# A change to a kernel

A Trainium2 kernel in Tile for eight cores. Each change is traced through the code before it is run; then its result is given, and at the end why.

## The kernel

This version passes the check below. Parts that the changes do not touch are left out, as marked.

~~~python
import concourse.bass as bass
import concourse.tile as tile
from concourse import mybir
from concourse.libnrt import (
    PhysicalAddress,
    get_dma_mask_from_physical,
    logical_to_physical_core_id,
)
from concourse.kernels.custom_comms.operand import DstId, remote_transfer
dt = mybir.dt
AF = mybir.ActivationFunctionType
ALU = mybir.AluOpType
AX = mybir.AxisListType
F32, F32R, BF16, F16, I32 = dt.float32, dt.float32r, dt.bfloat16, dt.float16, dt.int32
NODE = 128
CHIP = [list(range(8))]
SHIFT = 70.0
TWO22 = 1.5 * 4194304.0
def input_shard_spec():
    b = ("core_a", "core_b")
    return {
        "L0_attn_x": (b, "hbm", None),
        "L0_c": (b, None),
        "L1_c": (b, None),
    }
def phys_ids(slot):
    return [logical_to_physical_core_id(lg, slot, trn_type="TRN2") for lg in range(NODE)]
def peer_of(arm, rank_of):
    phys = phys_ids(arm.node_id_4 & 1)
    me_l = phys.index(arm.pa.phys)
    me_r = me_l % 8
    to_r = rank_of(me_r)
    pd = phys[me_l - me_r + to_r]
    mask = get_dma_mask_from_physical(arm.pa.phys, pd)
    pa = PhysicalAddress.from_phys(pd)
    return me_r, DstId(rid=pa.rid, pnc=pa.pnc), mask
def p2p(tc, name, src, dst_of, rank_of, acquire, n_from, nsend=16):
    same = phys_ids(0) == phys_ids(1)
    with tc.collective(replica_groups=CHIP, shared_outs=[acquire], sems=1, stream=name) as cc:
        for arm in tc.SwitchCoreId([mybir.EngineType.Pool], n=NODE if same else 4 * NODE):
            me, to, mask = peer_of(arm, rank_of)
            eng = [e for e in range(16) if mask >> e & 1][:nsend]
            assert len(eng) == nsend, (me, mask)
            cc.remote_dma_fused([
                remote_transfer(
                    dst_ids=[to], dma_engine_mask=sum(1 << e for e in eng),
                    remote_sem=cc.sems[0].sem, src=src, dst=dst_of(me),
                )
            ])
            if n_from(me):
                cc.wait_inc(cc.sems[0], n_from(me) * nsend, acquire=[acquire])
def kernel(tc, ins, outs):
    nc = tc.nc
    V, S, G, T = nc.vector, nc.scalar, nc.gpsimd, nc.tensor
    out = outs[0]
    xin = ins["L0_attn_x"]
    PSUM = bass.MemoryType.PSUM
    NT = 8
    cp_cm = tc.tile_pool(name="const", bufs=1)
    cp = cp_cm.__enter__()
    l0_cm = tc.tile_pool(name="l0", bufs=1)
    l0 = l0_cm.__enter__()
    with tc.high_priority():
        warm = cp.tile([1, 1], F32, name="warm")
        V.memset(warm[:], 0.0)
        S.activation(warm[:], warm[:], AF.Tanh)
        idf = cp.tile([128, 128], F32, name="idf")
        V.memset(idf[:], 1.0)
        G.affine_select(out=idf[:], in_=idf[:], pattern=[[-1, 128]], compare_op=ALU.is_equal, fill=0.0, base=0, channel_multiplier=1)
        idb = cp.tile([128, 128], BF16, name="idb")
        V.tensor_copy(out=idb[:], in_=idf[:])
    xb = l0.tile([128, NT, 256], BF16, name="xb")
    for i in range(4):
        nc.sync.dma_start(out=xb[:, 2 * i:2 * i + 2, :], in_=xin[0, 256 * i:256 * (i + 1), :].rearrange("(t p) c -> p t c", p=128))
    c2 = l0.tile([2, 2, 128], BF16, name="c2")
    nc.scalar.dma_start(out=c2[0:2, 0, :], in_=ins["L0_c"][0, :].rearrange("(k p) -> k p", p=128))
    nc.scalar.dma_start(out=c2[0:2, 1, :], in_=ins["L1_c"][0, :].rearrange("(k p) -> k p", p=128))
    wm = [l0.tile([128, 2, 1536], BF16, name=f"wm{l}", tag="wm") for l in range(1)]
    for j in range(3):
        nc.scalar.dma_start(out=wm[0][:, :, 512 * j:512 * j + 512], in_=ins["L0_wmod"][:, 512 * j:512 * j + 512].rearrange("(k p) c -> p k c", p=128))
    wqk0 = l0.tile([128, 4, 256], BF16, name="wqk0")
    nc.gpsimd.dma_start(out=wqk0[:], in_=ins["L0_attn_W_qk"][:, :].rearrange("(t p) c -> p t c", p=128))
    brow = l0.tile([1, 2, 256], BF16, name="brow")
    nc.gpsimd.dma_start(out=brow[:, 0, :], in_=ins["L0_attn_b_qk"][256:512].unsqueeze(0))
    nc.gpsimd.dma_start(out=brow[:, 1, :], in_=ins["L0_attn_lepe_b"][:].unsqueeze(0))
    win = l0.tile([128, 2, 64], BF16, name="win")
    nc.gpsimd.dma_start(out=win[:], in_=ins["L0_ffn_Win"][:, :].rearrange("(k p) m -> p k m", p=128))
    rows = l0.tile([2, 128], BF16, name="rows")
    nc.gpsimd.dma_start(out=rows[:, :], in_=ins["L0_attn_b_qk"][0:256].rearrange("(k p) -> k p", p=128))
    lw = l0.tile([128, 2, 3], BF16, name="lw")
    nc.sync.dma_start(out=lw[:], in_=ins["L0_attn_lepe_w"][:, 0, :].rearrange("(k p) t -> p k t", p=128))
    r24 = l0.tile([24, 128], BF16, name="r24")
    for i, n in enumerate(("W1", "b1", "W2")):
        nc.sync.dma_start(out=r24[8 * i:8 * i + 8, :], in_=ins[f"L0_ffn_{n}"][:, :].rearrange("(j m) h -> j (m h)", m=8))
    w1d = l0.tile([128, 16], BF16, name="w1d")
    nc.sync.dma_start(out=w1d[0:64, :], in_=ins["L0_ffn_W1"][:, :])
    nc.sync.dma_start(out=w1d[64:128, :], in_=ins["L0_ffn_W1"][:, :])
    bin2 = l0.tile([128, 1], BF16, name="bin2")
    nc.sync.dma_start(out=bin2[0:64, :], in_=ins["L0_ffn_bin_"][:].rearrange("(p o) -> p o", o=1))
    nc.sync.dma_start(out=bin2[64:128, :], in_=ins["L0_ffn_bin_"][:].rearrange("(p o) -> p o", o=1))
    woutp = l0.tile([128, 256], BF16, name="woutp")
    b2p = l0.tile([128, 1], BF16, name="b2p")
# ... lines 103 to 113 left out
    def late_loads():
        w = l0.tile([128, 2, 1536], BF16, name="wm1", tag="wm")
        nc.scalar.dma_start(out=w[:], in_=ins["L1_wmod"][:, :].rearrange("(k p) c -> p k c", p=128))
        wm.append(w)
        for n in ("q", "k", "v", "p"):
            w = l0.tile([128, 2, 256], BF16, name=f"w{n}")
# ... lines 120 to 126 left out
    for n in ("gate", "up"):
        w = cp.tile([128, 6, 256], BF16, name=f"w{n}")
        V.memset(w[:, 5, :], 0.0)
        wgu.append(w)
    wdn = cp.tile([128, 2, 704], BF16, name="wdn")
    mask8 = cp.tile([128, 8], F32, name="mask8")
# ... lines 133 to 135 left out
    ones = cp.tile([128, 128], F32, name="ones")
    V.memset(ones[:], 1.0)
    sel = cp.tile([128, 4, 32], F32, name="sel")
    V.memset(sel[:], 1.0)
    G.affine_select(out=sel[:], in_=sel[:], pattern=[[-32, 4], [0, 32]], compare_op=ALU.is_equal, fill=0.0, base=-16, channel_multiplier=1)
    nlo = cp.tile([128, 1], F32, name="nlo")
    V.memset(nlo[:], -1.0)
    G.affine_select(out=nlo[:], in_=nlo[:], pattern=[[0, 1]], compare_op=ALU.is_ge, fill=0.0, base=-64, channel_multiplier=1)
    nshift = cp.tile([128, 1], F32, name="nshift")
    V.memset(nshift[:], -SHIFT)
    par = cp.tile([128, 8, 2], F32, name="par")
# ... lines 147 to 149 left out
    fl = cp.tile([128, 2], F32, name="fl")
    pid = nc.vector.partition_id()
    V.tensor_copy(out=fl[:], in_=par[:, bass.ds(pid, 1), :].rearrange("p a b -> p (a b)"))
    def rsqrt(out_ap, var_ap, pool, n):
        v = pool.tile([128, n], F32, name="rs_v")
        y = pool.tile([128, n], F32, name="rs_y")
        t = pool.tile([128, n], F32, name="rs_t")
        V.tensor_scalar(out=v[:], in0=var_ap, scalar1=1e-5, scalar2=None, op0=ALU.add)
        V.tensor_scalar(out=y[:].bitcast(I32), in0=v[:].bitcast(I32), scalar1=1, scalar2=None, op0=ALU.logical_shift_right)
        V.tensor_scalar(out=y[:].bitcast(I32), in0=y[:].bitcast(I32), scalar1=-1.0, scalar2=float(0x5F3759DF), op0=ALU.mult, op1=ALU.add)
        V.tensor_scalar(out=v[:], in0=v[:], scalar1=-0.5, scalar2=None, op0=ALU.mult)
        for it in range(3):
            V.tensor_tensor(out=t[:], in0=y[:], in1=y[:], op=ALU.mult)
            V.tensor_tensor(out=t[:], in0=t[:], in1=v[:], op=ALU.mult)
            V.scalar_tensor_tensor(out=out_ap if it == 2 else y[:], in0=t[:], scalar=1.5, in1=y[:], op0=ALU.add, op1=ALU.mult)
    def ln_params(views, pool, P=128):
        n = len(views)
        st = pool.tile([128, n, 6], F32, name="ln_st")
        mv = pool.tile([128, n, 2], F32, name="ln_mv")
        r = pool.tile([128, n], F32, name="ln_r")
        m = pool.tile([128, n], F32, name="ln_m")
        for i, x_ in enumerate(views):
            V.bn_stats(out=st[:, i, :], in_=x_)
            V.bn_aggr(out=mv[:, i, :], in_=st[:, i, :])
        rsqrt(r[:], mv[:, :, 1], pool, n)
        V.scalar_tensor_tensor(out=m[:], in0=mv[:, :, 0], scalar=-1.0, in1=r[:], op0=ALU.mult, op1=ALU.mult)
        return r, m
    def quant(pool, x_, o_, nb, post, aux=V):
        n = nb * 16
        xv = x_.rearrange("p (b k) -> p b k", k=16)
        am = pool.tile([128, nb], F32, name=f"q_am{nb}")
        V.tensor_reduce(out=am[:], in_=xv, axis=AX.X, op=ALU.max, apply_absolute_value=True)
        V.tensor_scalar(out=am[:], in0=am[:], scalar1=1.0 / 6.0, scalar2=1e-12, op0=ALU.mult, op1=ALU.max)
        inv = pool.tile([128, nb], F32, name=f"q_inv{nb}")
        V.reciprocal(out=inv[:], in_=am[:])
        xn = pool.tile([128, n], F32, name=f"q_xn{nb}", tag="q_xn", bufs=2)
        V.tensor_scalar(out=inv[:], in0=inv[:], scalar1=1.0 - 2.0 ** -23, scalar2=None, op0=ALU.mult)
        V.tensor_tensor(out=xn[:].rearrange("p (b k) -> p b k", k=16), in0=xv, in1=inv[:].unsqueeze(2).to_broadcast([128, nb, 16]), op=ALU.mult)
        mg = pool.tile([128, n], F32, name=f"q_mg{nb}", tag="q_mg", bufs=2)
        V.tensor_scalar(out=mg[:].bitcast(I32), in0=xn[:].bitcast(I32), scalar1=0x7F800000, scalar2=None, op0=ALU.bitwise_and)
        V.tensor_scalar(out=mg[:], in0=mg[:], scalar1=1.0, scalar2=TWO22, op0=ALU.max, op1=ALU.mult)
        aux.tensor_tensor(out=xn[:], in0=xn[:], in1=mg[:], op=ALU.add)
        aux.tensor_tensor(out=xn[:], in0=xn[:], in1=mg[:], op=ALU.subtract)
        if post != 1.0:
            V.tensor_scalar(out=am[:], in0=am[:], scalar1=post, scalar2=None, op0=ALU.mult)
        aux.tensor_tensor(out=o_.rearrange("p (b k) -> p b k", k=16), in0=xn[:].rearrange("p (b k) -> p b k", k=16), in1=am[:].unsqueeze(2).to_broadcast([128, nb, 16]), op=ALU.mult)
    def signclamp(pool, ap, n):
        a = pool.tile([128, n], F32, name=f"sc{n}")
        V.tensor_scalar(out=a[:], in0=ap, scalar1=-1.0, scalar2=None, op0=ALU.mult)
        V.tensor_tensor(out=a[:], in0=a[:], in1=ap, op=ALU.max)
        V.tensor_scalar(out=a[:], in0=a[:], scalar1=0.25, scalar2=None, op0=ALU.max)
        s = pool.tile([128, n], F32, name=f"ss{n}")
        V.tensor_scalar(out=s[:], in0=ap, scalar1=0.0, scalar2=2.0, op0=ALU.is_ge, op1=ALU.mult)
        V.scalar_tensor_tensor(out=ap, in0=s[:], scalar=-1.0, in1=a[:], op0=ALU.add, op1=ALU.mult)
    xres = cp.tile([128, NT, 256], F32, name="xres")
    KT = cp.tile([128, 4, 2048], F16, name="KT")
    VT = cp.tile([128, 16, 16, 17], F32, name="VT")
    G.memset(VT[:, :, :, 16:17], 1.0)
    modB = [(l0, cp)[l].tile([128, 6, 256], F32, name=f"modB{l}") for l in range(2)]
    WqP = l0.tile([128, 2, 16, 2, 16], BF16, name="WqP")
    WkP = l0.tile([128, 2, 16, 2, 16], BF16, name="WkP")
    WvT = l0.tile([128, 2, 256], BF16, name="WvT")
    WpT = cp.tile([128, 4, 256], F32, name="WpT")
    QA = cp.tile([128, 4, 1024], F16, name="QA")
    QB = cp.tile([128, 4, 1024], F16, name="QB")
    nlor = cp.tile([128, 1], F32, name="nlor")
    V.tensor_reduce(out=nlor[:], in_=idf[:].rearrange("p (r u d) -> p r u d", u=2, d=16)[:, :, 1, :], axis=AX.XY, op=ALU.add, negate=True)
    w2_cm = tc.tile_pool(name="wk", bufs=2)
    wk = w2_cm.__enter__()
    ps_cm = tc.tile_pool(name="ps", bufs=2, space=PSUM)
    ps = ps_cm.__enter__()
    modC = []
    def modulation(l):
        pc = ps.tile([128, 512], F32, name="pA")
        pcb = pc[:].bitcast(BF16)
        T.transpose(pcb[:, 0:2], c2[0:2, l, :], idb[0:2, 0:2])
        sc = wk.tile([128, 2], F32, name="sc")
        V.tensor_copy(out=sc[:], in_=pcb[:, 0:2])
        th = wk.tile([128, 2], F32, name="th")
        S.activation(th[:], sc[:], AF.Tanh, scale=0.5)
        V.tensor_scalar(out=th[:], in0=th[:], scalar1=1.0, scalar2=0.5, op0=ALU.add, op1=ALU.mult)
        V.tensor_tensor(out=sc[:], in0=sc[:], in1=th[:], op=ALU.mult)
        hl = wk.tile([128, 2, 2], BF16, name="hl")
        V.tensor_copy(out=hl[:, 0, :], in_=sc[:])
        V.tensor_tensor(out=hl[:, 1, :], in0=sc[:], in1=hl[:, 0, :], op=ALU.subtract)
        rep = wk.tile([128, 2, 2, 128], BF16, name="rep")
        V.tensor_copy(out=rep[:], in_=hl[:].unsqueeze(3).to_broadcast([128, 2, 2, 128]))
        for j in range(3):
            pm = ps.tile([128, 512], F32, name="pA")
# ... lines 239 to 248 left out
        mc = cp.tile([128, 6, 2], F32, name=f"modC{l}")
        pm = ps.tile([128, 512], F32, name="pA")
# ... lines 251 to 253 left out
        V.tensor_copy(out=mc[:].rearrange("p a b -> p (a b)"), in_=pm[:, 0:12])
        modC.append(mc)
    SA, CA, GA, SB, CB, GB = range(6)
    with tc.high_priority():
        modulation(0)
    def wtrans(dst_fn, src, nt, eng=None):
        for t in range(nt):
            for k in range(2):
                pw = ps.tile([128, 512], F32, name="pA")
                pwb = pw[:].bitcast(BF16)
                T.transpose(pwb[:, 0:128], src[:, t, 128 * k:128 * k + 128], idb[:])
                dst_fn(k, t, pwb[:, 0:128])
    WqkT = l0.tile([128, 2, 512], F32R, name="WqkT")
    wtrans(lambda k, t, p: V.tensor_copy(out=WqkT[:, k, 128 * t:128 * t + 128], in_=p), wqk0, 4)
    colC = cp.tile([128, 40], F32, name="colC")
    pr = ps.tile([128, 512], F32, name="pA")
    prb = pr[:].bitcast(BF16)
    T.transpose(prb[:, 0:2], rows[:], idb[0:2, 0:2])
    V.tensor_copy(out=colC[:, 0:2], in_=prb[:, 0:2])
    onesb = l0.tile([1, 128], BF16, name="onesb")
    V.memset(onesb[:], 1.0)
    onesr = l0.tile([1, 128], F32R, name="onesr")
    V.tensor_copy(out=onesr[:], in_=ones[0:1, :])
    lrow = l0.tile([1, 256], F32R, name="lrow")
    V.tensor_tensor(out=lrow[:], in0=brow[:, 1, :], in1=modB[0][0:1, GA, :], op=ALU.mult)
    lwf = l0.tile([128, 2, 3], F32, name="lwf")
    V.tensor_tensor(out=lwf[:], in0=lw[:], in1=modC[0][:, GA, :].unsqueeze(2).to_broadcast([128, 2, 3]), op=ALU.mult)
    cdg = l0.tile([128, 2, 3, 256], F32R, name="cdg")
# ... lines 282 to 285 left out
    hT = l0.tile([128, 2, 1026], F32R, name="hT")
    xnr = l0.tile([128, NT, 2, 130], F32, name="xnr")
    V.memset(xnr[:, :, :, 128:130], 1.0)
    r0, m0 = ln_params([xb[:, t, :] for t in range(NT)], wk)
    for t in range(NT):
        V.tensor_scalar(out=xnr[:, t, :, 0:128], in0=xb[:, t, :].rearrange("p (k c) -> p k c", k=2), scalar1=r0[:, t:t + 1], scalar2=m0[:, t:t + 1], op0=ALU.mult, op1=ALU.add)
    def to_chan(dst, src_of, t4, mc, sh, sc_, off):
        for k in range(2):
            pt = ps.tile([128, 512], F32, name="pA")
            for j in range(4):
                T.transpose(pt[:, 128 * j:128 * j + 128], src_of(4 * t4 + j, k), idf[:])
            last = S.activation(dst[:, k, off + 512 * t4:off + 512 * t4 + 512], pt[:], AF.Identity, scale=mc[:, sc_, k:k + 1], bias=mc[:, sh, k:k + 1])
    for t4 in range(2):
        to_chan(hT, lambda t, k: xnr[:, t, k, 0:128], t4, modC[0], SA, CA, 1)
    late_loads()
    kv_ps = [ps.tile([128, 512], F32, name=f"pkv{k}", bufs=1) for k in range(2)]
    for t in range(NT):
        pk = ps.tile([128, 512], F32, name="pA")
# ... lines 304 to 306 left out
        e = wk.tile([128, 256], F32, name="ke", tag="au2")
        em = wk.tile([128, 256], F32, name="kem", tag="au")
        V.tensor_scalar(out=em[:], in0=pk[:, 0:256], scalar1=0.0, scalar2=None, op0=ALU.min)
        S.activation(e[:], em[:], AF.Exp)
        kf = wk.tile([128, 256], F32, name="kf")
        V.scalar_tensor_tensor(out=kf[:], in0=pk[:, 0:256], scalar=0.0, in1=e[:], op0=ALU.max, op1=ALU.add)
        for k in range(2):
            T.matmul(kv_ps[k][:, 0:130], kf[:, 128 * k:128 * k + 128], xnr[:, t, k, :], start=(t == 0), stop=(t == NT - 1))
    snd = l0.tile([128, 2, 132], F32, name="snd")
    for k in range(2):
        V.tensor_copy(out=snd[:, k, 0:130], in_=kv_ps[k][:, 0:130])
        V.tensor_copy(out=snd[:, k, 130:131], in_=hT[:, k, 1024:1025].bitcast(F32))
        V.tensor_copy(out=snd[:, k, 131:132], in_=hT[:, k, 1:2].bitcast(F32))
    rcv = cp.tile([128, 2, 132], F32, name="rcv")
    V.memset(rcv[:], 0.0)
    p2p(tc, "kv", snd[:].rearrange("p a b -> p (a b)"), lambda me: rcv[:].rearrange("p a b -> p (a b)"), lambda r: r ^ 1, rcv[:].rearrange("p a b -> p (a b)"), lambda me: 1)
    qT = l0.tile([128, 2, 1024], F32R, name="qT")
    for t4 in range(2):
        for m in range(2):
            pq = ps.tile([128, 512], F32, name="pA")
            for k in range(2):
                T.matmul(pq[:], WqkT[:, k, 128 * m:128 * m + 128], hT[:, k, 1 + 512 * t4:513 + 512 * t4], start=(k == 0), stop=(k == 1))
            em = wk.tile([128, 512], F32, name="qem", bufs=2)
            V.tensor_scalar(out=em[:], in0=pq[:], scalar1=colC[:, m:m + 1], scalar2=0.0, op0=ALU.add, op1=ALU.min)
            e = wk.tile([128, 512], F32, name="qe", bufs=2)
            S.activation(e[:], em[:], AF.Exp)
            r = wk.tile([128, 512], F32, name="qr", bufs=2)
            V.tensor_scalar(out=r[:], in0=pq[:], scalar1=colC[:, m:m + 1], scalar2=0.0, op0=ALU.add, op1=ALU.max)
            V.tensor_tensor(out=qT[:, m, 512 * t4:512 * t4 + 512], in0=r[:], in1=e[:], op=ALU.add)
    pr = ps.tile([128, 512], F32, name="pA")
    prb = pr[:].bitcast(BF16)
    T.transpose(prb[:, 0:24], r24[:], idb[0:24, 0:24])
    V.tensor_copy(out=colC[:, 16:40], in_=prb[:, 0:24])
    winD = l0.tile([128, 2, 2, 64], F32, name="winD")
    V.tensor_copy(out=winD[:], in_=win[:].unsqueeze(2).to_broadcast([128, 2, 2, 64]))
    m64 = wk.tile([128, 64], F32, name="m64")
    V.tensor_tensor(out=m64[:], in0=idf[:, 0:64], in1=idf[:, 64:128], op=ALU.add)
    Wex = l0.tile([128, 64, 16], F32R, name="Wex")
    V.tensor_tensor(out=Wex[:], in0=m64[:].unsqueeze(2).to_broadcast([128, 64, 16]), in1=w1d[:].unsqueeze(1).to_broadcast([128, 64, 16]), op=ALU.mult)
    Wct = l0.tile([128, 8, 32], F32, name="Wct")
# ... lines 347 to 349 left out
        V.tensor_scalar(out=Wct[:, j, o:o + 8], in0=mask8[:], scalar1=colC[:, 32 + j:33 + j], scalar2=None, op0=ALU.mult)
    binf = l0.tile([128, 1], F32, name="binf")
    V.tensor_copy(out=binf[:], in_=bin2[:])
    b2f = l0.tile([128, 1], F32, name="b2f")
    V.tensor_copy(out=b2f[:], in_=b2p[:])
    WoG = l0.tile([128, 256], F32, name="WoG")
    V.tensor_tensor(out=WoG[:], in0=woutp[:], in1=modB[0][:, GB, :], op=ALU.mult)
    modulation(1)
    def dup(w):
        def f(k, t, p):
            V.tensor_copy(out=w[:, k, 8 * t:8 * t + 8, :, :], in_=p.rearrange("p (r d) -> p r d", d=16).unsqueeze(2).to_broadcast([128, 8, 2, 16]))
        return f
# ... lines 362 to 364 left out
    wpp = l0.tile([128, 2, 16, 32], BF16, name="wpp")
# ... lines 366 to 368 left out
        V.tensor_copy(out=wpp[:, t, :, 0:16], in_=wl1["p"][:, t, :].rearrange("p (r d) -> p r d", d=16))
    for t in range(2):
        for g in range(4):
            pw = ps.tile([128, 512], F32, name="pA")
            pwb = pw[:].bitcast(BF16)
            T.transpose(pwb[:, 0:128], wpp[:, t, 4 * g:4 * g + 4, :].rearrange("p a b -> p (a b)"), idb[:])
            V.tensor_tensor(out=WpT[:, g, 128 * t:128 * t + 128], in0=pwb[:, 0:128], in1=modB[1][:, GA, 128 * t:128 * t + 128], op=ALU.mult)
    kvs = l0.tile([128, 2, 130], F32, name="kvs")
    V.tensor_tensor(out=kvs[:], in0=snd[:, :, 0:130], in1=rcv[:, :, 0:130], op=ALU.add)
    for k in range(2):
        V.tensor_scalar(out=hT[:, k, 0:1], in0=rcv[:, k, 130:131], scalar1=fl[:, 0:1], scalar2=None, op0=ALU.mult)
        V.tensor_scalar(out=hT[:, k, 1025:1026], in0=rcv[:, k, 131:132], scalar1=fl[:, 1:2], scalar2=None, op0=ALU.mult)
    kvb = l0.tile([128, 2, 272], F32R, name="kvb")
    G.memset(kvb[:].bitcast(F32).rearrange("p a b -> p (a b)"), 0.0)
    for k in range(2):
        cs = slice(128 * k, 128 * k + 128)
        u = wk.tile([128, 128], F32, name="kvu")
        V.tensor_tensor(out=u[:], in0=kvs[:, k, 0:128], in1=modB[0][:, CA, cs], op=ALU.mult)
        u2 = wk.tile([128, 128], F32, name="kvu2")
        V.scalar_tensor_tensor(out=u2[:], in0=modB[0][:, SA, cs], scalar=kvs[:, k, 128:129], in1=u[:], op0=ALU.mult, op1=ALU.add)
        V.scalar_tensor_tensor(out=u[:], in0=u2[:], scalar=1.0 / 2048.0, in1=modB[0][:, GA, cs], op0=ALU.mult, op1=ALU.mult)
        V.tensor_tensor(out=kvb[:, k, cs].rearrange("p (a b) -> p a b", b=16), in0=u[:].rearrange("p (a b) -> p a b", b=16), in1=mask8[:].unsqueeze(2).to_broadcast([128, 8, 16]), op=ALU.mult)
        V.tensor_scalar(out=kvb[:, k, 256 + 8 * k:264 + 8 * k], in0=mask8[:], scalar1=kvs[:, k, 128:129], scalar2=1.0 / 2048.0, op0=ALU.mult, op1=ALU.mult)
    def l0_attn(t):
        pn = ps.tile([128, 512], F32, name="pA")
        pe = ps.tile([128, 512], F32, name="pB", bufs=3)
# ... lines 395 to 400 left out
        zr = wk.tile([128, 16], F32, name="zr")
        V.tensor_scalar(out=zr[:], in0=pn[:, 256:272], scalar1=1e-6, scalar2=None, op0=ALU.add)
        V.reciprocal(out=zr[:], in_=zr[:])
        u = wk.tile([128, 256], F32, name="au")
        V.tensor_tensor(out=u[:].rearrange("p (h d) -> p h d", d=16), in0=pn[:, 0:256].rearrange("p (h d) -> p h d", d=16), in1=zr[:].unsqueeze(2).to_broadcast([128, 16, 16]), op=ALU.mult)
        u2 = wk.tile([128, 256], F32, name="au2")
        V.tensor_tensor(out=u2[:], in0=xb[:, t, :], in1=pe[:, 0:256], op=ALU.add)
        (G if t < 4 else V).tensor_tensor(out=xres[:, t, :], in0=u[:], in1=u2[:], op=ALU.add)
    def norm_tiles(dstt, views, pool):
        r, m = ln_params(views, pool)
        for i, x_ in enumerate(views):
            V.tensor_scalar(out=dstt[:, i, 0:256], in0=x_, scalar1=r[:, i:i + 1], scalar2=m[:, i:i + 1], op0=ALU.mult, op1=ALU.add)
    fT = l0.tile([128, 2, 1024], F32, name="fT", tag="xnr")
    def norm4(t4):
        xn = wk.tile([128, 4, 256], F32, name="xn4", bufs=2)
        norm_tiles(xn, [xres[:, 4 * t4 + j, :] for j in range(4)], wk)
        return lambda t, k: xn[:, t % 4, 128 * k:128 * k + 128]
    def l0_ffn(t4):
        p_s = ps.tile([128, 512], F32, name="pA")
        for k in range(2):
            T.matmul(p_s[:], winD[:, k, :, :].rearrange("p a b -> p (a b)"), fT[:, k, 512 * t4:512 * t4 + 512], start=(k == 0), stop=(k == 1))
        s2 = wk.tile([128, 512], F32, name="s2", tag="qem", bufs=2)
        V.tensor_scalar(out=s2[:], in0=p_s[:], scalar1=binf[:, 0:1], scalar2=None, op0=ALU.add)
        shi = wk.tile([128, 512], F32R, name="shi", tag="qe", bufs=2)
        V.tensor_copy(out=shi[:], in_=s2[:])
        shl = wk.tile([128, 512], F32R, name="shl", tag="qr", bufs=2)
        V.scalar_tensor_tensor(out=shl[:], in0=shi[:].bitcast(F32), scalar=nlo[:, 0:1], in1=s2[:], op0=ALU.mult, op1=ALU.add)
        pg = ps.tile([128, 512], F32, name=f"pkv{t4}", bufs=1)
        hid = []
        for ji, j in enumerate((0, 2, 4, 6, 1, 3, 5, 7)):
            px = ps.tile([128, 512], F32, name="pB", bufs=3)
            T.matmul(px[:], Wex[:, 8 * j:8 * j + 8, :].rearrange("p a b -> p (a b)"), shl[:], start=True, stop=True)
            hd = wk.tile([128, 512], F32, name="hid", bufs=4)
            if ji % 2 == 0:
                S.activation(hd[:], px[:], AF.Relu, bias=colC[:, 24 + j:25 + j])
            else:
                V.tensor_scalar(out=hd[:], in0=px[:], scalar1=colC[:, 24 + j:25 + j], scalar2=0.0, op0=ALU.add, op1=ALU.max)
            c = j // 2
            T.matmul(pg[32 * c:32 * c + 32, :], Wct[:, j, :], hd[:], start=(j % 2 == 0), stop=(j % 2 == 1), tile_position=(0, 32 * c), skip_group_check=True)
        gs = wk.tile([128, 512], F32, name="gs", bufs=1)
        V.tensor_scalar(out=gs[:], in0=pg[:], scalar1=b2f[:, 0:1], scalar2=None, op0=ALU.add)
        for j in range(4):
            t = 4 * t4 + j
            po = ps.tile([128, 512], F32, name="pA")
            T.matmul(po[:, 0:256], gs[:, 128 * j:128 * j + 128], WoG[:], start=True, stop=True)
            V.tensor_tensor(out=xres[:, t, :], in0=xres[:, t, :], in1=po[:, 0:256], op=ALU.add)
    h1 = l0.tile([128, 2, 2, 2, 512], F16, name="h1", tag="hT")
    h1o = l0.tile([128, 2, 2, 2, 512], F16, name="h1o", tag="qT")
    G.memset(h1o[:].rearrange("p a b c d -> p (a b c d)"), 0.0)
    def flat(ap):
        return ap.rearrange("p a b c -> p (a b c)")
    def hilo_cols(dst, t4, src_of):
        for k in range(2):
            pt = ps.tile([128, 512], F32, name="pA")
            for j in range(4):
                T.transpose(pt[:, 128 * j:128 * j + 128], src_of(4 * t4 + j, k), idf[:])
            sc_, sh = modC[1][:, CA, k:k + 1], modC[1][:, SA, k:k + 1]
            hf = KT[:, 2 * t4 + k, 1024:2048].bitcast(F32)
            S.activation(hf, pt[:], AF.Identity, scale=sc_, bias=sh)
            S.activation(dst[:, t4, 0, k, :], pt[:], AF.Identity, scale=sc_, bias=sh)
            V.tensor_tensor(out=dst[:, t4, 1, k, :], in0=hf, in1=dst[:, t4, 0, k, :], op=ALU.subtract)
    def mm4(o, lhs_of, rhs_of):
        n = 0
        for e in range(2):
            for k in range(2):
                T.matmul(o, lhs_of(e, k), rhs_of(e, k), start=(n == 0), stop=(n == 3))
                n += 1
    def projq(t4):
        cs = slice(512 * t4, 512 * t4 + 512)
        for g in range(4):
            pq = ps.tile([128, 512], F32, name="pA")
            mm4(pq[:], lambda e, k: WqP[:, k, 4 * g:4 * g + 4, :, :].rearrange("p a b c -> p (a b c)"), lambda e, k: h1[:, t4, e, k, :])
            S.copy(out=QA[:, g, cs], in_=pq[:])
            V.tensor_tensor(out=QB[:, g, cs], in0=pq[:], in1=QA[:, g, cs], op=ALU.subtract)
    def projk(src, t4, off):
        cs = slice(off + 512 * t4, off + 512 * t4 + 512)
        for g in range(4):
            pq = ps.tile([128, 512], F32, name="pA")
            mm4(pq[:], lambda e, k: WkP[:, k, 4 * g:4 * g + 4, :, :].rearrange("p a b c -> p (a b c)"), lambda e, k: src[:, t4, e, k, :])
            khi = wk.tile([128, 512], F16, name="khi", tag="au2")
            (S.copy if g % 2 else V.tensor_copy)(out=khi[:], in_=pq[:])
            V.scalar_tensor_tensor(out=KT[:, g, cs], in0=khi[:], scalar=nlor[:, 0:1], in1=pq[:], op0=ALU.mult, op1=ALU.add)
    def projv(src, t, off):
        pv_ = ps.tile([128, 512], F32, name="pB", bufs=3)
        ts = slice(128 * (t % 4), 128 * (t % 4) + 128)
        mm4(pv_[:, 0:256], lambda e, k: src[:, t // 4, e, k, ts], lambda e, k: WvT[:, k, :])
        V.tensor_copy(out=VT[:, off + t, :, 0:16], in_=pv_[:, 0:256].rearrange("p (h d) -> p h d", d=16))
    for t in range(4):
# ... lines 489 to 515 left out
    CHUNKS = [(256 * i, 256) for i in range(4)]
    NQ = 256
    gp_cm = tc.tile_pool(name="gp", bufs=1)
    gp = gp_cm.__enter__()
    wgT = [gp.tile([128, 2, 704], F32R, name=f"wgT{i}") for i in range(2)]
    wdT = gp.tile([128, 6, 256], BF16, name="wdT")
    gath, oall = [], []
    for c, (q0, nq) in enumerate(CHUNKS):
        gt = gp.tile([128, 8, nq // 128, 256], BF16, name=f"gath{c}")
        gath.append(gt)
        oall.append(gp.tile([128, nq // 128, 256], BF16, name=f"oall{c}"))
    w3_cm = tc.tile_pool(name="w3", bufs=1)
    w3 = w3_cm.__enter__()
    def quant_weights(pM):
        for i in range(2):
            for t in range(0, 6, 2):
                q = w3.tile([128, 704], F32, name="wq")
                xf = w3.tile([128, 704], F32, name="th", bufs=2)
                G.tensor_copy(out=xf[:, 0:512], in_=wgu[i][:, t:t + 2, :].rearrange("p a b -> p (a b)"))
                quant(w3, xf[:, 0:512], q[:, 0:512], 32, 1.0)
                yield 2 if t or i else 5
                pw = pM.tile([128, 512], F32, name="pm")
                n = 256 if t < 4 else 192
                for k in range(2):
                    for u in range(2):
                        m = 128 if t + u < 5 else 64
                        T.transpose(pw[:, 256 * k + 128 * u:256 * k + 128 * u + m], q[0:m, 256 * u + 128 * k:256 * u + 128 * k + 128], idf[0:m, 0:m])
                V.tensor_copy(out=wgT[i][:, :, 128 * t:128 * t + n], in_=pw[:].rearrange("p (k c) -> p k c", k=2)[:, :, 0:n])
                yield 1
        for t in range(2):
            q = w3.tile([128, 704], F32, name="wq")
            xf = w3.tile([128, 704], F32, name="th", bufs=2)
            G.tensor_copy(out=xf[:], in_=wdn[:, t, :])
            quant(w3, xf[:], q[:], 44, 1.0)
            yield 4
            for j0 in range(0, 6, 3):
                pw = pM.tile([128, 512], F32, name="pm")
                for j in range(j0, j0 + 3):
                    n = 128 if j < 5 else 64
                    T.transpose(pw[0:n, 128 * (j - j0):128 * (j - j0) + 128], q[:, 128 * j:128 * j + n], idf[:])
                for j in range(j0, j0 + 3):
                    n = 128 if j < 5 else 64
                    V.tensor_tensor(out=wdT[0:n, j, 128 * t:128 * t + 128], in0=pw[0:n, 128 * (j - j0):128 * (j - j0) + 128], in1=modB[1][0:n, GB, 128 * t:128 * t + 128], op=ALU.mult)
                yield 2
    def outproj(c, j, pM):
        t = CHUNKS[c][0] // 128 + j
        po = pM.tile([128, 512], F32, name="pm")
        for g in range(4):
            T.matmul(po[:, 0:256], oT[c % 2][:, g, 128 * j:128 * j + 128], WpT[:, g, :], start=(g == 0), stop=(g == 3))
        V.tensor_tensor(out=xres[:, t, :], in0=xres[:, t, :], in1=po[:, 0:256], op=ALU.add)
    def ffn_norm(c, aff):
        t0 = CHUNKS[c][0] // 128
        r, m = ln_params([xres[:, t0 + j, :] for j in range(2)], w3)
        xqs = []
        for j in range(2):
            hb = w3.tile([128, 256], F32, name="hb", bufs=2)
            V.tensor_scalar(out=hb[:], in0=xres[:, t0 + j, :], scalar1=r[:, j:j + 1], scalar2=m[:, j:j + 1], op0=ALU.mult, op1=ALU.add)
            aff.tensor_tensor(out=hb[:], in0=hb[:], in1=modB[1][:, CB, :], op=ALU.mult)
            aff.tensor_tensor(out=hb[:], in0=hb[:], in1=modB[1][:, SB, :], op=ALU.add)
            xq = w3.tile([128, 256], F32, name="xq", bufs=2)
            quant(w3, hb[:], xq[:], 16, 1.0)
            xqs.append(xq)
        return xqs
    def ffn_xt(xq, pM, evac):
        xqT = w3.tile([128, 2, 128], F32R, name="xqT", bufs=2)
        pt = pM.tile([128, 512], F32, name="pm")
        for k in range(2):
            T.transpose(pt[:, 128 * k:128 * k + 128], xq[:, 128 * k:128 * k + 128], idf[:])
        evac(out=xqT[:].rearrange("p a b -> p (a b)"), in_=pt[:, 0:256])
        return xqT
    def ffn_gu(xqT, th, cs, pM):
        w = cs.stop - cs.start
        pg = pM.tile([128, 512], F32, name="pm")
        for i in range(2):
            for k in range(2):
                T.matmul(pg[:, 256 * i:256 * i + w], xqT[:, k, :], wgT[i][:, k, cs], start=(k == 0), stop=(k == 1), skip_group_check=True)
        S.activation(th[:, cs], pg[:, 0:w], AF.Tanh, scale=0.5)
        V.scalar_tensor_tensor(out=th[:, cs], in0=th[:, cs], scalar=1.0, in1=pg[:, 0:w], op0=ALU.add, op1=ALU.mult)
        V.scalar_tensor_tensor(out=th[:, cs], in0=th[:, cs], scalar=0.5, in1=pg[:, 256:256 + w], op0=ALU.mult, op1=ALU.mult)
    def ffn_ht(hq, pM, evac):
        pb = pM.tile([128, 512], F32, name="pm")
        pbb = pb[:].bitcast(BF16)
        hqT = w3.tile([128, 6, 128], BF16, name="hqT", bufs=2)
        for k in range(6):
            n = 128 if k < 5 else 64
            T.transpose(pbb[0:n, 128 * k:128 * k + 128], hq[:, 128 * k:128 * k + n], idb[:])
        evac(out=hqT[:, 0:5, :].rearrange("p a b -> p (a b)"), in_=pbb[:, 0:640])
        evac(out=hqT[0:64, 5, :], in_=pbb[0:64, 640:768])
        return hqT
    def ffn_down(c, j, hqT, pM):
        pd = pM.tile([128, 512], F32, name="pm")
        for k in range(6):
            n = 128 if k < 5 else 64
            T.matmul(pd[:, 0:256], hqT[0:n, k, :], wdT[0:n, k, :], start=(k == 0), stop=(k == 5))
        V.tensor_tensor(out=oall[c][:, j, :], in0=xres[:, CHUNKS[c][0] // 128 + j, :], in1=pd[:, 0:256], op=ALU.add)
    GU = [slice(0, 256), slice(256, 512), slice(512, 704)]
    def new_th():
        return w3.tile([128, 704], F32, name="th", bufs=2)
    def quant_h(th, aux=V):
        hq = w3.tile([128, 704], BF16, name="hq", bufs=2)
        quant(w3, th[:], hq[:], 44, 1.0, aux)
        return hq
    def exact_rows(c, pS, pM, eb):
        qlo = CHUNKS[c][0]
        Ss = [pS.tile([128, 1024], F32, name="Sp") for _ in range(2)]
        tp = pS.tile([128, 1024], F32, name="Sp")
        acc = pM.tile([128, 512], F32, name="pm")
        E = eb.tile([128, 1024], F32, name="E")
        ET = eb.tile([128, 1024], F32, name="E")
        kg = w3.tile([128, 1024], F32, name="kg")
        kg16 = kg[:].bitcast(F16)
        qg = w3.tile([128, 2, 128], F16, name="qg")
        for t in range(2):
            ot = w3.tile([128, 4, 4, 32], F32, name="otok")
            V.memset(ot[:].rearrange("p a b c -> p (a b c)"), 0.0)
            V.memset(ot[:, 0, 0, 16:17], 1.0)
            qs = slice(qlo + 128 * t, qlo + 128 * t + 128)
            with tc.For_i(0, 4) as g:
                V.tensor_copy(out=kg16, in_=KT[:, bass.ds(g, 1), :].rearrange("p a b -> p (a b)"))
                for qq in range(2):
                    V.tensor_copy(out=qg[:, qq, :], in_=(QA, QB)[qq][:, bass.ds(g, 1), qs].rearrange("p a b -> p (a b)"))
                for r in range(4):
                    rs = slice(32 * r, 32 * r + 32)
                    for kb in range(4):
                        for qq in range(2):
                            T.matmul(Ss[kb // 2][:, 512 * (kb % 2):512 * (kb % 2) + 512], qg[rs, qq, :], kg16[rs, 512 * kb:512 * kb + 512], start=(qq == 0), stop=(qq == 1), tile_position=(32 * r, 0), skip_group_check=True)
                    mx = w3.tile([128, 4], F32, name="fmx")
                    for f in range(2):
                        V.tensor_reduce(out=mx[:, f:f + 1], in_=Ss[f][:], axis=AX.X, op=ALU.max)
                    V.tensor_tensor(out=mx[:, 2:3], in0=mx[:, 0:1], in1=mx[:, 1:2], op=ALU.max)
                    V.tensor_scalar(out=mx[:, 3:4], in0=mx[:, 2:3], scalar1=-0.25, scalar2=None, op0=ALU.mult)
                    for f in range(2):
                        S.activation(E[:], Ss[f][:], AF.Exp, scale=0.25, bias=mx[:, 3:4])
                        for j in range(8):
                            T.transpose(tp[:, 128 * j:128 * j + 128], E[:, 128 * j:128 * j + 128], idf[:])
                        V.tensor_copy(out=ET[:], in_=tp[:])
                        for j in range(8):
                            kt = 8 * f + j
                            T.matmul(acc[:, 0:17], ET[:, 128 * j:128 * j + 128], VT[:, kt, bass.ds(4 * g + r, 1), :].rearrange("p a b -> p (a b)"), start=(kt == 0), stop=(kt == 15))
                    rr = w3.tile([128, 1], F32, name="frr")
                    V.reciprocal(out=rr[:], in_=acc[:, 16:17])
                    V.tensor_scalar(out=ot[:, bass.ds(g, 1), r, 0:16].rearrange("p a b -> p (a b)"), in0=acc[:, 0:16], scalar1=rr[:, 0:1], scalar2=None, op0=ALU.mult)
            for g in range(4):
                pt = acc
                T.transpose(pt[:, 0:128], ot[:, g, :, :].rearrange("p a b -> p (a b)"), idf[:])
                V.tensor_copy(out=oT[c % 2][:, g, 128 * t:128 * t + 128], in_=pt[:, 0:128])
    def check(c, pM):
        with tc.high_priority():
            k = chk[c % 2]
            bad = w3.tile([128, 3], F32, name="bad")
            V.tensor_reduce(out=bad[:, 0:1], in_=k[:, 0, :], axis=AX.X, op=ALU.max)
            V.tensor_reduce(out=bad[:, 1:2], in_=k[:, 1, :], axis=AX.X, op=ALU.min)
            V.tensor_scalar(out=bad[:, 0:1], in0=bad[:, 0:1], scalar1=1e30, scalar2=None, op0=ALU.is_gt)
            V.tensor_scalar(out=bad[:, 1:2], in0=bad[:, 1:2], scalar1=1e-35, scalar2=None, op0=ALU.is_lt)
            V.tensor_tensor(out=bad[:, 2:3], in0=bad[:, 0:1], in1=bad[:, 1:2], op=ALU.add)
            pf = pM.tile([128, 512], F32, name="pm")
            T.matmul(pf[0:1, 0:1], bad[:, 2:3], ones[:, 0:1], start=True, stop=True)
            flag = w3.tile([1, 1], I32, name="flag", bufs=2)
            V.tensor_copy(out=flag[:], in_=pf[0:1, 0:1])
        return flag
    def guard(c, flag):
        rv = nc.values_load(flag[0:1, 0:1], min_val=0, max_val=256)
        with tc.If(rv > 0):
            exact_rows(c, *pools)
    def ffn(c, pM, evac, aff):
        G.memset(gath[c][:], 0.0)
        if c < 3:
            flag = check(c, pM)
            yield 4
            guard(c, flag)
        for j in range(2):
            outproj(c, j, pM)
            yield 1
        xqs = ffn_norm(c, aff)
        yield 4
        tA = ffn_xt(xqs[0], pM, evac)
        yield 1
        thA = new_th()
        for i in range(2):
            ffn_gu(tA, thA, GU[i], pM)
            yield 2
        tB = ffn_xt(xqs[1], pM, evac)
        yield 1
        ffn_gu(tA, thA, GU[2], pM)
        yield 2
        hA = quant_h(thA)
        thB = new_th()
        for i in range(3):
            ffn_gu(tB, thB, GU[i], pM)
            yield 2
        hB = quant_h(thB)
        hTA = ffn_ht(hA, pM, evac)
        yield 1
        ffn_down(c, 0, hTA, pM)
        yield 3
        hTB = ffn_ht(hB, pM, evac)
        yield 1
        ffn_down(c, 1, hTB, pM)
        yield 1
        gather(c)
    def gather(c):
        q0, nq = CHUNKS[c]
        gt = gath[c]
        p2p(tc, f"out{c}", oall[c][:].rearrange("p a b -> p (a b)"), lambda me: gt[:, me, :, :].rearrange("p a b -> p (a b)"), lambda r: 0,
            gt[:].rearrange("p r a b -> p (r a b)"), lambda me: 8 if me == 0 else 0, nsend=8)
        ov = out[:, :, :].rearrange("b (h t p) c -> p b h t c", h=2, p=128)
        t0, nt = q0 // 128, nq // 128
        for r in range(8):
            nc.sync.dma_start(out=ov[:, r // 2, r % 2, t0:t0 + nt, :], in_=gt[:, r, :, :])
    oT = [w3.tile([128, 4, NQ], F32, name=f"oT{i}") for i in range(2)]
    chk = [w3.tile([128, 2, 4], F32, name=f"chk{i}") for i in range(2)]
    pools = []
    EPE, EACT = mybir.EngineType.PE, mybir.EngineType.Activation
    with tc.tile_pool(name="pS", bufs=3, space=PSUM) as pS, tc.tile_pool(name="pV", bufs=1, space=PSUM) as pV, \
            tc.tile_pool(name="pM", bufs=1, space=PSUM) as pM, tc.tile_pool(name="eb", bufs=6) as eb, \
            tc.manual_schedule(engines={EPE, EACT}):
        pools.extend([pS, pM, eb])
        PVt = pV.tile([128, 512], F32, name="PVt")
        V.memset(PVt[:], 0.0)
        def scores(c, g, kp):
            qs = slice(CHUNKS[c][0], CHUNKS[c][0] + NQ)
            Ss = [pS.tile([128, 1024], F32, name="Sp") for _ in range(2)]
            for i in range(2):
                kt = 2 * kp + i
                for qq in range(2):
                    for h in range(4):
                        o = 512 * (h % 2) + NQ * i
                        T.matmul(Ss[h // 2][:, o:o + NQ], KT[32 * h:32 * h + 32, g, 128 * kt:128 * kt + 128], (QA, QB)[qq][32 * h:32 * h + 32, g, qs], start=(qq == 0), stop=(qq == 1), tile_position=(32 * h, 0), skip_group_check=True)
            Es = []
            for f in range(2):
                E = eb.tile([128, 1024], F32, name="E")
                S.activation(E[:], Ss[f][:], AF.Exp, scale=0.25, bias=nshift[:, 0:1])
                Es.append(E)
            return Es
        def pv(c, g, kp, Es):
            for i in range(2):
                kt = 2 * kp + i
                for h in range(4):
                    o = 512 * (h % 2) + NQ * i
                    T.matmul(PVt[32 * h:32 * h + 17, 0:NQ], VT[:, kt, 4 * g + h, :], Es[h // 2][:, o:o + NQ], start=(kt == 0), stop=(kt == 15), tile_position=(0, 32 * h), skip_group_check=True)
        def fin(c, g):
            osb = w3.tile([128, NQ], F32, name="osb", bufs=2)
            S.copy(out=osb[:], in_=PVt[:, 0:NQ])
            rc = w3.tile([128, NQ], F32, name="rc", bufs=2)
            with tc.high_priority():
                V.tensor_scalar(out=rc[:], in0=osb[:], scalar1=1e-36, scalar2=None, op0=ALU.max)
                V.reciprocal(out=rc[:], in_=rc[:])
            yield 3
            Db = pM.tile([128, 512], F32, name="pm")
            T.matmul(Db[:, 0:NQ], sel[:].rearrange("p a b -> p (a b)"), rc[:], start=True, stop=True)
            with tc.high_priority():
                V.tensor_tensor(out=oT[c % 2][:, g, :], in0=osb[:], in1=Db[:, 0:NQ], op=ALU.mult)
                V.tensor_reduce(out=chk[c % 2][:, 0, g:g + 1], in_=Db[:, 0:NQ], axis=AX.X, op=ALU.max)
                V.tensor_reduce(out=chk[c % 2][:, 1, g:g + 1], in_=Db[:, 0:NQ], axis=AX.X, op=ALU.min)
        jobs = []
        def step():
            for job in list(jobs):
                job[1] -= 1
                if job[1] <= 0:
                    nxt = next(job[0], None)
                    if nxt is None:
                        jobs.remove(job)
                    else:
                        job[1] = nxt
        prev = None
        jobs.append([quant_weights(pM), 0])
        for c in range(4):
            for g in range(4):
                for kp in range(8):
                    step()
                    Es = scores(c, g, kp)
                    if prev is not None:
                        pv(*prev)
                        if prev[2] == 7:
                            jobs.append([fin(prev[0], prev[1]), 0])
                            if prev[1] == 3:
                                jobs.append([ffn(prev[0], pM, V.tensor_copy, G), 5])
                    prev = (c, g, kp, Es)
        while len(jobs) > 0:
            step()
        pv(*prev)
        for _ in fin(3, 3):
            pass
        guard(3, check(3, pM))
    with tc.tile_pool(name="pT", bufs=6, space=PSUM) as pT:
        G.memset(gath[3][:], 0.0)
        for j in range(2):
            outproj(3, j, pT)
        xqs = ffn_norm(3, V)
        xqT = [ffn_xt(xqs[j], pT, S.copy) for j in range(2)]
        th = [new_th() for j in range(2)]
        hq = [w3.tile([128, 704], BF16, name="hq", bufs=2) for j in range(2)]
        for cs in GU:
            for j in range(2):
                ffn_gu(xqT[j], th[j], cs, pT)
            for j in range(2):
                quant(w3, th[j][:, cs], hq[j][:, cs], (cs.stop - cs.start) // 16, 1.0)
        for j in range(2):
            ffn_down(3, j, ffn_ht(hq[j], pT, S.copy), pT)
    gather(3)
    w3_cm.__exit__(None, None, None)
    gp_cm.__exit__(None, None, None)
    cp_cm.__exit__(None, None, None)
~~~

## The check

Each version is built for the chip and then run in the instruction-level simulator with its race detector on. The run must end, and the outputs must be finite and agree with the reference within bounds. A version can fail by a data race, a semaphore race, a deadlock, NaN or inf, wrong values, a read of memory that it has not written, or a refusal by the build. The simulator fills memory that was never written with NaN and refuses most reads of bytes that still belong to an earlier tile. Tile gives a tile its slot at its first write; tiles of one tag take their slots in the order in which the code first writes them, while other ready work may be reordered; a deadlock over slots is found when the kernel is built.

## Change 1, to the kernel above

~~~diff
--- before.py
+++ after.py
@@ -420,9 +420,9 @@
         for k in range(2):
             T.matmul(p_s[:], winD[:, k, :, :].rearrange("p a b -> p (a b)"), fT[:, k, 512 * t4:512 * t4 + 512], start=(k == 0), stop=(k == 1))
         s2 = wk.tile([128, 512], F32, name="s2", tag="qem", bufs=2)
-        V.tensor_scalar(out=s2[:], in0=p_s[:], scalar1=binf[:, 0:1], scalar2=None, op0=ALU.add)
+        S.activation(s2[:], p_s[:], AF.Identity, bias=binf[:, 0:1])
         shi = wk.tile([128, 512], F32R, name="shi", tag="qe", bufs=2)
-        V.tensor_copy(out=shi[:], in_=s2[:])
+        S.activation(shi[:], p_s[:], AF.Identity, bias=binf[:, 0:1])
         shl = wk.tile([128, 512], F32R, name="shl", tag="qr", bufs=2)
         V.scalar_tensor_tensor(out=shl[:], in0=shi[:].bitcast(F32), scalar=nlo[:, 0:1], in1=s2[:], op0=ALU.mult, op1=ALU.add)
         pg = ps.tile([128, 512], F32, name=f"pkv{t4}", bufs=1)
@@ -438,7 +438,7 @@
             c = j // 2
             T.matmul(pg[32 * c:32 * c + 32, :], Wct[:, j, :], hd[:], start=(j % 2 == 0), stop=(j % 2 == 1), tile_position=(0, 32 * c), skip_group_check=True)
         gs = wk.tile([128, 512], F32, name="gs", bufs=1)
-        V.tensor_scalar(out=gs[:], in0=pg[:], scalar1=b2f[:, 0:1], scalar2=None, op0=ALU.add)
+        S.activation(gs[:], pg[:], AF.Identity, bias=b2f[:, 0:1])
         for j in range(4):
             t = 4 * t4 + j
             po = ps.tile([128, 512], F32, name="pA")
@@ -557,19 +557,19 @@
                     n = 128 if j < 5 else 64
                     V.tensor_tensor(out=wdT[0:n, j, 128 * t:128 * t + 128], in0=pw[0:n, 128 * (j - j0):128 * (j - j0) + 128], in1=modB[1][0:n, GB, 128 * t:128 * t + 128], op=ALU.mult)
                 yield 2
-    def outproj(c, j, pM):
+    x3 = w3.tile([128, 2, 256], F32, name="x3")
+    def outproj(c, j, pM, src=None):
         t = CHUNKS[c][0] // 128 + j
         po = pM.tile([128, 512], F32, name="pm")
         for g in range(4):
-            T.matmul(po[:, 0:256], oT[c % 2][:, g, 128 * j:128 * j + 128], WpT[:, g, :], start=(g == 0), stop=(g == 3))
-        V.tensor_tensor(out=xres[:, t, :], in0=xres[:, t, :], in1=po[:, 0:256], op=ALU.add)
+            T.matmul(po[:, 0:256], (oT[c % 2] if src is None else src)[:, g, 128 * j:128 * j + 128], WpT[:, g, :], start=(g == 0), stop=(g == 3))
+        V.tensor_tensor(out=x3[:, j, :], in0=xres[:, t, :], in1=po[:, 0:256], op=ALU.add)
     def ffn_norm(c, aff):
-        t0 = CHUNKS[c][0] // 128
-        r, m = ln_params([xres[:, t0 + j, :] for j in range(2)], w3)
+        r, m = ln_params([x3[:, j, :] for j in range(2)], w3)
         xqs = []
         for j in range(2):
             hb = w3.tile([128, 256], F32, name="hb", bufs=2)
-            V.tensor_scalar(out=hb[:], in0=xres[:, t0 + j, :], scalar1=r[:, j:j + 1], scalar2=m[:, j:j + 1], op0=ALU.mult, op1=ALU.add)
+            V.tensor_scalar(out=hb[:], in0=x3[:, j, :], scalar1=r[:, j:j + 1], scalar2=m[:, j:j + 1], op0=ALU.mult, op1=ALU.add)
             aff.tensor_tensor(out=hb[:], in0=hb[:], in1=modB[1][:, CB, :], op=ALU.mult)
             aff.tensor_tensor(out=hb[:], in0=hb[:], in1=modB[1][:, SB, :], op=ALU.add)
             xq = w3.tile([128, 256], F32, name="xq", bufs=2)
@@ -607,7 +607,7 @@
         for k in range(6):
             n = 128 if k < 5 else 64
             T.matmul(pd[:, 0:256], hqT[0:n, k, :], wdT[0:n, k, :], start=(k == 0), stop=(k == 5))
-        V.tensor_tensor(out=oall[c][:, j, :], in0=xres[:, CHUNKS[c][0] // 128 + j, :], in1=pd[:, 0:256], op=ALU.add)
+        V.tensor_tensor(out=oall[c][:, j, :], in0=x3[:, j, :], in1=pd[:, 0:256], op=ALU.add)
     GU = [slice(0, 256), slice(256, 512), slice(512, 704)]
     def new_th():
         return w3.tile([128, 704], F32, name="th", bufs=2)
@@ -615,13 +615,9 @@
         hq = w3.tile([128, 704], BF16, name="hq", bufs=2)
         quant(w3, th[:], hq[:], 44, 1.0, aux)
         return hq
-    def exact_rows(c, pS, pM, eb):
+    def exact_rows(c, dst, pM, Ss, tp, E, ET):
         qlo = CHUNKS[c][0]
-        Ss = [pS.tile([128, 1024], F32, name="Sp") for _ in range(2)]
-        tp = pS.tile([128, 1024], F32, name="Sp")
         acc = pM.tile([128, 512], F32, name="pm")
-        E = eb.tile([128, 1024], F32, name="E")
-        ET = eb.tile([128, 1024], F32, name="E")
         kg = w3.tile([128, 1024], F32, name="kg")
         kg16 = kg[:].bitcast(F16)
         qg = w3.tile([128, 2, 128], F16, name="qg")
@@ -658,13 +654,12 @@
             for g in range(4):
                 pt = acc
                 T.transpose(pt[:, 0:128], ot[:, g, :, :].rearrange("p a b -> p (a b)"), idf[:])
-                V.tensor_copy(out=oT[c % 2][:, g, 128 * t:128 * t + 128], in_=pt[:, 0:128])
-    def check(c, pM):
+                V.tensor_copy(out=dst[:, g, 128 * t:128 * t + 128], in_=pt[:, 0:128])
+    def check(c0, c1, pM):
         with tc.high_priority():
-            k = chk[c % 2]
             bad = w3.tile([128, 3], F32, name="bad")
-            V.tensor_reduce(out=bad[:, 0:1], in_=k[:, 0, :], axis=AX.X, op=ALU.max)
-            V.tensor_reduce(out=bad[:, 1:2], in_=k[:, 1, :], axis=AX.X, op=ALU.min)
+            V.tensor_reduce(out=bad[:, 0:1], in_=chk[:, 0, 4 * c0:4 * c1], axis=AX.X, op=ALU.max)
+            V.tensor_reduce(out=bad[:, 1:2], in_=chk[:, 1, 4 * c0:4 * c1], axis=AX.X, op=ALU.min)
             V.tensor_scalar(out=bad[:, 0:1], in0=bad[:, 0:1], scalar1=1e30, scalar2=None, op0=ALU.is_gt)
             V.tensor_scalar(out=bad[:, 1:2], in0=bad[:, 1:2], scalar1=1e-35, scalar2=None, op0=ALU.is_lt)
             V.tensor_tensor(out=bad[:, 2:3], in0=bad[:, 0:1], in1=bad[:, 1:2], op=ALU.add)
@@ -673,18 +668,31 @@
             flag = w3.tile([1, 1], I32, name="flag", bufs=2)
             V.tensor_copy(out=flag[:], in_=pf[0:1, 0:1])
         return flag
-    def guard(c, flag):
+    def guard(chunks, flag):
         rv = nc.values_load(flag[0:1, 0:1], min_val=0, max_val=256)
+        pS, pM, eb = pools
         with tc.If(rv > 0):
-            exact_rows(c, *pools)
+            bufs = [pS.tile([128, 1024], F32, name="Sp") for _ in range(3)] + [eb.tile([128, 1024], F32, name="E") for _ in range(2)]
+            tl = (pM, bufs[:2]) + tuple(bufs[2:])
+            for c in chunks[:-1]:
+                exact_rows(c, oT[1], *tl)
+                for _ in ffn_body(c, pM, V.tensor_copy, V, oT[1]):
+                    pass
+            exact_rows(chunks[-1], oT[chunks[-1] % 2], *tl)
     def ffn(c, pM, evac, aff):
         G.memset(gath[c][:], 0.0)
-        if c < 3:
-            flag = check(c, pM)
+        if c == 2:
+            flag = check(0, 3, pM)
             yield 4
-            guard(c, flag)
+            guard([0, 1, 2], flag)
+            gather(0)
+        yield from ffn_body(c, pM, evac, aff)
+        if c == 2:
+            gather(1)
+            gather(2)
+    def ffn_body(c, pM, evac, aff, src=None):
         for j in range(2):
-            outproj(c, j, pM)
+            outproj(c, j, pM, src)
             yield 1
         xqs = ffn_norm(c, aff)
         yield 4
@@ -712,7 +720,6 @@
         yield 1
         ffn_down(c, 1, hTB, pM)
         yield 1
-        gather(c)
     def gather(c):
         q0, nq = CHUNKS[c]
         gt = gath[c]
@@ -723,7 +730,7 @@
         for r in range(8):
             nc.sync.dma_start(out=ov[:, r // 2, r % 2, t0:t0 + nt, :], in_=gt[:, r, :, :])
     oT = [w3.tile([128, 4, NQ], F32, name=f"oT{i}") for i in range(2)]
-    chk = [w3.tile([128, 2, 4], F32, name=f"chk{i}") for i in range(2)]
+    chk = w3.tile([128, 2, 16], F32, name="chk")
     pools = []
     EPE, EACT = mybir.EngineType.PE, mybir.EngineType.Activation
     with tc.tile_pool(name="pS", bufs=3, space=PSUM) as pS, tc.tile_pool(name="pV", bufs=1, space=PSUM) as pV, \
@@ -765,8 +772,8 @@
             T.matmul(Db[:, 0:NQ], sel[:].rearrange("p a b -> p (a b)"), rc[:], start=True, stop=True)
             with tc.high_priority():
                 V.tensor_tensor(out=oT[c % 2][:, g, :], in0=osb[:], in1=Db[:, 0:NQ], op=ALU.mult)
-                V.tensor_reduce(out=chk[c % 2][:, 0, g:g + 1], in_=Db[:, 0:NQ], axis=AX.X, op=ALU.max)
-                V.tensor_reduce(out=chk[c % 2][:, 1, g:g + 1], in_=Db[:, 0:NQ], axis=AX.X, op=ALU.min)
+                V.tensor_reduce(out=chk[:, 0, 4 * c + g:4 * c + g + 1], in_=Db[:, 0:NQ], axis=AX.X, op=ALU.max)
+                V.tensor_reduce(out=chk[:, 1, 4 * c + g:4 * c + g + 1], in_=Db[:, 0:NQ], axis=AX.X, op=ALU.min)
         jobs = []
         def step():
             for job in list(jobs):
@@ -796,7 +803,7 @@
         pv(*prev)
         for _ in fin(3, 3):
             pass
-        guard(3, check(3, pM))
+        guard([3], check(3, 4, pM))
     with tc.tile_pool(name="pT", bufs=6, space=PSUM) as pT:
         G.memset(gath[3][:], 0.0)
         for j in range(2):
~~~

### Trace

1. The hunks in order:
 - `l0_ffn`: `s2`, `shi` (F32R) and `gs` move from VectorE to ScalarE Identity with a `[128,1]` bias. The PSUM sources are `p_s` (tag `pA`) and `pg` (`pkv{t4}`).
 - `outproj`, `ffn_norm`, `ffn_down`: a new `x3` [128,2,256] F32 in `w3` takes the attention residual, `xres` is now only read, and `outproj` gains `src`.
 - `exact_rows`: takes `dst, pM, Ss, tp, E, ET`. The `Sp` and `E` tiles are made by the caller.
 - `check(c0, c1, pM)`: reads columns of one `chk` [128,2,16].
 - `guard(chunks, flag)`: recomputes several chunks in one `If`, running `ffn_body` for all but the last, with `oT[1]` as destination.
 - `ffn` is split into `ffn` and `ffn_body`. Chunks 0 to 2 are checked together at c=2, and gathers 0, 1, 2 move there.
 - `fin` writes `chk` columns 4c+g. The tail calls `guard([3], check(3, 4, pM))`.

2. Are the new ScalarE operands legal? `p_s` and `pg` are F32 in PSUM, which ScalarE reads. `binf` and `b2f` are F32 [128,1], written by `V.tensor_copy` before the `l0_ffn` definition. Outputs are in SBUF. An F32R output from an Identity activation already exists in `to_chan`, into `hT`.
 The Trainium skill's ScalarE page gives `func(scale * in + bias)` with a pointer bias, so `s2` and `shi` come from the same sum, `shi` in F32R.

3. Does the hi/lo split survive? `nlo` is 0 on partitions 0-63 and -1 on 64-127. The low half of `shl` is therefore `s2` rounded by VectorE, and the high half is `s2 - shi`, with `shi` rounded by ScalarE. If the two engines round to F32R alike, the sum is as before. The Trainium skill does not say whether they do. A difference would be confined to float32r rounding of one operand; this stays a small numeric doubt.

4. Who writes `x3` before it is read? `outproj(c, 0)` and `outproj(c, 1)` write `x3[:, 0, :]` and `x3[:, 1, :]`. `ffn_norm` follows, and `ffn_down(c, j)` reads `x3[:, j, :]`. `xres` keeps its layer-0 value, so a second `outproj` of a chunk starts from the clean residual.

5. Does one `x3` suffice for overlapping generators? The yields in `ffn_body` are 1+1+4+1+2+2+1+2+2+2+2+1+3+1+1 = 26. `ffn(0)` is appended in chunk 1's step 0 with delay 5, so it starts at step 5 and ends at step 31. `ffn(1)` does the same in chunk 2. `ffn(2)` starts at step 5 of chunk 3, so no two bodies interleave. Across the boundary, Tile's write-after-read tracking on `x3` orders the accesses. The tail `outproj(3, ...)` comes after `while len(jobs) > 0`.

6. Is `oT` intact when an `outproj` reads it? `fin(0,3)` is appended at chunk 1 step 0, starts at step 1, yields 3 and writes `oT[0][:,3]` at step 4. `outproj(0, 0)` is at step 5. `fin(1,3)` and `outproj(1, ...)` repeat this with `oT[1]`. The earliest `fin(2,0)` write to `oT[0]` is at chunk 2 step 12, long after.

7. Does the guard's use of `oT[1]` destroy chunk 3? `ffn(2)` runs `check` at step 5, then yields 4 and runs `guard` at step 9. `fin(3,0)` is appended in step 8 after its pv. It first resumes at step 9, behind `ffn(2)` in the `jobs` list, where it only issues `osb` and `rc`. It writes `oT[1][:,0,:]` at step 12.
 In code order every `oT[1]` access of the `If` precedes chunk 3's first write. Tile keeps that order even under `high_priority`, because the accesses overlap in the same tile. Chunk 2 is recomputed into `oT[2 % 2]` = `oT[0]`, which `ffn_body(2)` reads next.

8. Are all `chk` columns written before `check(0, 3, pM)`? It reads 0:12. The last, column 11, comes from `fin(2,3)` at chunk 3 step 4, one step before the check. The final check reads 12:16. Column 15 comes from the `for _ in fin(3, 3)` loop, and column 14 from `fin(3,2)`, drained by the while loop. No unwritten column is read.

9. Could slots lock up in the `If`? `pS` has 3 slots and the guard asks for three `Sp`. Earlier holders are freed by the Exp activations that `scores` issues. `eb` has 6, of which `prev` holds two, and the guard takes two.
 In `pM` (one slot), chunk 0's `acc` is last read by the four copies at t=1. Then come the `pm` tiles of `ffn_body`, each consumed before the next is needed, then chunk 1's `acc`. The Db of `fin(3,0)` is not yet requested, since it lies after `yield 3`.
 `kg`, `qg` and `otok` have one slot each and are reused only after the previous call's loops. `th`, `hq`, `hqT`, `xqT`, `hb` and `xq` have two slots and at most two live tiles. No cycle forms.

10. Do the calls fit? `tl = (pM, bufs[:2]) + tuple(bufs[2:])` yields pM, the two-element Ss, tp, E, ET, matching `exact_rows(c, dst, pM, Ss, tp, E, ET)`. For `[3]`, `chunks[:-1]` is empty and the destination is `oT[1]`. The generator in the guard is drained by a for loop, and its yields do not reach `step`. `pools` is filled before any step.

11. Do the gathers move safely? `oall[0]` and `oall[1]` have their own tiles and may be rewritten only inside the `If`. `gather(0)` follows the `If`, and 1 and 2 follow `ffn_body(2)`. `gath[0]`, `gath[1]` and `gath[2]` were each zeroed at the start of `ffn(c)`. Streams `out0` to `out3` each own a semaphore through `sems=1`, and each is called once. All cores issue 0, 1, 2, 3 in the same order, outside any `If`. The hidden handshake inside the collective is not judged here.

12. Space, bytes per partition, small tiles rounded to 32:
 - `cp`: large tiles `xres` 8192, `KT` 16384, `VT` 17408, `modB1` 6144, `WpT` 4096, `QA`+`QB` 16384, `wgu` 6144, `wdn` 2816, plus `rcv` 1056 and small ones, 80960.
 - `gp`: `wgT` 11264, `wdT` 3072, `gath` 32768, `oall` 4096, in all 51200.
 - `w3`: `wq` 2816, `th` 5632, `q_xn`+`q_mg` 11264, amax/inv 896, `x3` 2048, ln 256, `hb`+`xq`+`xqT` 6144, `hqT` 3072, `hq` 2816, `kg` 4096, `qg` 512, `otok` 2048, four small 160, `osb`+`rc` 4096, `oT` 8192, `chk` 128, in all 54176.
 - `eb`: 24576.
 The total is 210912. The Trainium skill's SBUF page leaves about 208 KiB after the descriptor scratch. It fits with about 1,900 to spare, given that `l0` and `wk` close in left-out lines and no hidden `cp` tile exceeds this.

13. What if chunk 0 or 1 has bad sums? Its first `ffn_body` then runs on unchecked `oT`, where the old code replaced it first. The sums are clamped at 1e-36, so underflow stays finite. An Exp overflow would put inf on the way, but only if 0.25·score − 70 exceeds about 88. The final `oall` would still be replaced.

14. No fault was found. The riskiest new access is the guard's use of `oT[1]` at step 9, closed by `fin(3,0)` writing only at step 12, after its `yield 3`. Remaining doubts are the thin margin of about 1,900 bytes, the F32R rounding of step 3 and the nested `If`. The forecast is a pass.

Verdict before the run: it passes the check (chance of passing: 79 in 100).

### Result

The version passed the check.

## Why change 1 passed

A near version deadlocked:

~~~text
concourse.bass_interp.DeadlockException: Deadlock detected!
Tile E_7473 (needed by I-7468, BassTileConditionalBlock from kernel.py::677) is waiting for a slot of tag 'E' (without tag= or offset=, a tile's tag is its name) of pool 'eb' (bufs=6); only 2 of that tag's slots are held (by E_7442, E_7444), but this control-flow block can't start until as many are free as its body uses.
If the tiles on a line above must be live at the same time, raise bufs= for their tag or give some of them another tag.
Core 0, ins I-9302, BassTileSwitchBlock from kernel.py::40 deadlocked waiting for instruction I-8145, InstTensorTensor from kernel.py::610 to complete in instruction I-9302
[cut]
~~~

From that version to this one:

~~~diff
--- before.py
+++ after.py
@@ -616,11 +616,7 @@
         quant(w3, th[:], hq[:], 44, 1.0, aux)
         return hq
-    def exact_rows(c, dst, pS, pM, eb):
+    def exact_rows(c, dst, pM, Ss, tp, E, ET):
         qlo = CHUNKS[c][0]
-        Ss = [pS.tile([128, 1024], F32, name="Sp") for _ in range(2)]
-        tp = pS.tile([128, 1024], F32, name="Sp")
         acc = pM.tile([128, 512], F32, name="pm")
-        E = eb.tile([128, 1024], F32, name="E")
-        ET = eb.tile([128, 1024], F32, name="E")
         kg = w3.tile([128, 1024], F32, name="kg")
         kg16 = kg[:].bitcast(F16)
@@ -675,10 +671,13 @@
     def guard(chunks, flag):
         rv = nc.values_load(flag[0:1, 0:1], min_val=0, max_val=256)
+        pS, pM, eb = pools
         with tc.If(rv > 0):
+            bufs = [pS.tile([128, 1024], F32, name="Sp") for _ in range(3)] + [eb.tile([128, 1024], F32, name="E") for _ in range(2)]
+            tl = (pM, bufs[:2]) + tuple(bufs[2:])
             for c in chunks[:-1]:
-                exact_rows(c, oT[1], *pools)
-                for _ in ffn_body(c, pools[1], V.tensor_copy, V, oT[1]):
+                exact_rows(c, oT[1], *tl)
+                for _ in ffn_body(c, pM, V.tensor_copy, V, oT[1]):
                     pass
-            exact_rows(chunks[-1], oT[chunks[-1] % 2], *pools)
+            exact_rows(chunks[-1], oT[chunks[-1] % 2], *tl)
     def ffn(c, pM, evac, aff):
         G.memset(gath[c][:], 0.0)
~~~

The easiest place to break was the `If` in `guard([0, 1, 2], flag)`, whose body now runs `exact_rows` three times. The deciding rule comes from the message: "this control-flow block can't start until as many are free as its body uses."

In the near version each `exact_rows` call made its own `E` and `ET`. Three calls name six `E` tiles, and `eb` has `bufs=6`. When the guard is issued from `step()`, the loop still holds the last pair of `Es` in `prev`. Their readers, `pv(*prev)`, come only after `step()` and `scores`, and `tc.manual_schedule` keeps PE in the written order, so they stand behind the block. The message agrees with this: two slots are held, by E_7442 and E_7444. Six are wanted and four are free, though the calls run one after another.

Here `bufs = [... for _ in range(3)] + [... for _ in range(2)]` is made once in the `If`, and `exact_rows(c, oT[1], *tl)` reuses it. The body needs two `E`, and four are free. The three `Sp` are obtainable, because their Exp activations were issued before the guard.

The reported wait of I-9302 on I-8145 is likely a consequence of that stalled block. The kernel before the change made only two `E` per `If`, which protected it.

On a chip. No chip run of this version is shown, and a pass in the simulator leaves that open.

The trace in hindsight. Step 9 decided it: six `E` slots, two held by `prev`, two taken by the guard. It did not state the rule that a block can't start until the slots its body uses are free, but its count satisfies that rule. Step 9 is wrong that `otok` is reused only after the previous call's loops: `ot` is made for each `t`, so its one slot is also reused inside a call, after the four transposes that read it.

Step 8 is false in "column 14 from `fin(3,2)`, drained by the while loop". That job is appended in trip 24 of chunk 3, first resumes at step 25 and writes at step 28, inside the 32-trip loop. Step 14's "nested `If`" is also wrong: no printed `If` lies inside another; `exact_rows` nests a `For_i` in it.

The pass settles the margin of about 1,900 bytes of step 12, which rests on left-out lines, and step 3's rounding doubt as far as the simulator's check reaches. If the `If` was not taken in the run, the recomputed values are not run.

To carry over. When an `If` body is made to call a helper several times, count every tile of each tag the whole body first writes, up to that tag's `bufs` (three `kg` share one slot here and pass), and compare it with the slots left free by tiles whose readers are held behind the block, as `tc.manual_schedule` holds `pv(*prev)` here; make shared scratch tiles once in the block.
